# A change to a kernel

A Trainium2 kernel in raw Bass. Each change is traced through the code before it is run; then its result is given, and at the end why.

## The inputs

From the reference program:

~~~python
kernel_name = 'mk_gnn_preln_d2_gnn_r16_3212a0'
~~~

The reference program's inputs, by name, type and shape:

~~~text
x: float32 [6250, 16]
src: int32 [206250]
dst: int32 [206250]
edge_attr_16: float32 [206250, 16]
edge_type_230: int32 [206250]
L0_gnn_rel_weight: float32 [230, 16, 16]
L0_gnn_loop_weight: float32 [16, 16]
L0_gnn_rel_emb: float32 [230, 16]
L1_gnn_W_msg: float32 [16, 256]
L1_gnn_b_msg: float32 [256]
L1_gnn_W_attn: float32 [16, 256]
L1_gnn_b_attn: float32 [256]
~~~

## The kernel

This version passes the check below. Parts that the changes do not touch are left out, as marked.

~~~python
from contextlib import ExitStack
import concourse.bass as bass
from concourse import mybir
F32 = mybir.dt.float32
BF16 = mybir.dt.bfloat16
I32 = mybir.dt.int32
I16 = mybir.dt.int16
U32 = mybir.dt.uint32
ALU = mybir.AluOpType
ACT = mybir.ActivationFunctionType
AX = mybir.AxisListType
ds = bass.ds
N, D, E, R = 6250, 16, 206250, 230
PN = 125
C = N // PN
GP = 128
GC = -(-N // GP)
LASTP = N - (GC - 1) * GP
IO = D * D
BLK = 6
NBW = 8
S = BLK * NBW
MINB = 3
HALF = BLK // 2
NHW, MINH = 2 * NBW, 2 * MINB
NV = 128
# ... lines 27 to 29 left out
NW = 9 * WCH
KE = 6 * D + 4
HI, MID, LO = 0, 3 * D, 5 * D
# ... lines 33 to 35 left out
ROW = 110
NROW = E // ROW
# ... lines 38 to 43 stand in the diff
EPS = 1e-6
MIN_NORM = 1e-10
# ... lines 46 to 52 stand in the diff
            return ctx.enter_context(nc.sbuf_tensor(name, shape, dt))
        def sem(name):
            return ctx.enter_context(nc.semaphore(name))
        arena = sb("arena", [128, 2 * S * IO])
        def at(off, n, p=PN, dt=F32):
            v = arena[0:p, off:off + n]
            return v if dt is F32 else v.bitcast(dt)
# ... lines 60 to 70 left out
        src_sb = at(17300, EPP, dt=I32)
        htan6 = at(18960, C * KT // 2).bitcast(BF16).rearrange("p (c j k) -> p c j k", j=6, k=D + 1)
        winint, winpos = at(o, WCH, GC, I32), at(o + WCH, WCH, GC)
# ... lines 74 to 79 stand in the diff
            return at(o + NROW + (C + 1) * ROW + i * C * D, GC * D, GP).rearrange("p (c d) -> p c d", d=D)
# ... lines 81 to 87 stand in the diff
        tabtmp = stage[0:1, 4608:4608 + NW // 2].bitcast(I16)
        wraw, wres = stage[0:D + 1, 11100:11100 + 2 * IO], stage[0:D + 1, 11612:11612 + 2 * IO]
# ... lines 90 to 97 left out
        sl = work[0:GP, S * D:S * D + 6 * S].rearrange("p (j s) -> p j s", s=S)
        macc = work[0:GP, 0:BLK * IO].rearrange("p (s c) -> p s c", c=IO)
# ... lines 100 to 116 stand in the diff
        h2 = gtmp(4)
        lamsum = sb("lamsum", [GP, GC + 1])
        tabs = sb("tabs", [128, NW], I16)
        ident = sb("ident", [128, 128])
        identb = sb("identb", [128, 128], BF16)
        tri = sb("tri", [PN, PN])
        ones = sb("ones", [GP, GP])
# ... lines 124 to 130 stand in the diff
        iotaf = sb("iotaf", [GP, NV])
        firsts = sb("firsts", [PN, RPP])
        cnt = sb("cnt", [PN, C + 1])
        rowi = sb("rowi", [PN, C + 1], I32)
        start0 = sb("start0", [PN, C + 1])
        key = sb("key", [PN, C])
# ... lines 137 to 142 stand in the diff
        nrm = sb("nrm", [GP, 8, C])
        bstf = sb("bstf", [GP, 2])
        bst = sb("bst", [GP, 2], I32)
        rem = sb("rem", [GP, 2])
        keep = sb("keep", [GP, 2])
        keepbig = sb("keepbig", [GP, 2])
        blkidx = sb("blkidx", [GP, 2, S], I32)
# ... lines 150 to 161 stand in the diff
        psW = ctx.enter_context(nc.psum_tensor("psW", [128, 2, 1024], F32))
        psS = ctx.enter_context(nc.psum_tensor("psS", [128, 512], F32))
# ... lines 164 to 176 stand in the diff
        tgath, hgath = (m["tg0"], m["tg1"]), (m["hg0"], m["hg1"])
        block = ctx.enter_context(nc.Block())
        def bc(v, n):
            return v.unsqueeze(len(v.shape)).to_broadcast(list(v.shape) + [n])
# ... lines 181 to 183 left out
        def window(eng, k):
            v = eng.value_load(tabgn[:, ds(k, 1)], min_val=0, max_val=GC * NHW + NHW - 1)
            return v // NHW, v % NHW + 1
# ... lines 187 to 189 left out
        def _(sp):
            sp.dma_start(rec[:, :, 0:D], x.rearrange("(p c) d -> p c d", p=PN)).then_inc(m["x_in"], 16)
            sp.dma_start(dst_sb, dst.rearrange("(p e) -> p e", p=PN)).then_inc(m["dst_in"], 16)
            sp.wait_ge(m["wzero"], 1)
            sp.dma_start(relW[0:D, 0:RO].rearrange("i (r o) -> i r o", o=D), relw.rearrange("r i o -> i r o")).then_inc(m["relw_in"], 16)
            sp.dma_start(relW[D:D + 1, 0:RO], relemb.rearrange("(a r) o -> a (r o)", a=1)).then_inc(m["relw_in"], 16)
# ... lines 196 to 202 stand in the diff
            sp.wait_ge(m["rsplit"], 1)
            for j, part in enumerate((0, 1, 2, 0, 1, 0)):
                sp.dma_start(relW6[j * (D + 1):(j + 1) * (D + 1), :], rparts[:, part, :]).then_inc(m["relw6_in"], 16)
# ... lines 206 to 213 stand in the diff
                    sp.wait_ge(m["tbl_sb"], t * 8 + (4 * j + 4 + 2))
# ... lines 215 to 230 stand in the diff
            pool.memset(tri[:], 1.0).then_inc(m["init"], 1)
# ... lines 232 to 238 left out
            pool.wait_ge(m["firsts_ready"], 1)
            pool.dma_start(first_d.rearrange("(p c) -> p c", p=PN), firsts[:]).then_inc(m["firsts_dram"], 16)
# ... lines 241 to 243 left out
            for c in range(C + 1):
                pool.indirect_dma_start(out=dstblk[:, c, :], out_offset=None, in_=dst.rearrange("(r w) -> r w", w=ROW),
                                        in_offset=bass.IndirectOffsetOnAxis(ap=rowi[:, c:c + 1].bitcast(U32), axis=0)).then_inc(m["rows_in"], 16)
# ... lines 247 to 249 left out
            for c in range(C):
                pool.indirect_dma_start(out=info_d, out_offset=bass.IndirectOffsetOnAxis(ap=ranki[:, c:c + 1].bitcast(U32), axis=0),
                                        in_=rec[:, c, :], in_offset=None).then_inc(m["info_dram"], 16)
# ... lines 253 to 255 left out
            for a in (0, full // 2):
                pool.dma_start(info[:, a:a + full // 2, :],
                               info_d[a * GP:(a + full // 2) * GP, :].rearrange("(g p) w -> p g w", p=GP)).then_inc(m["info_in"], 16)
            pool.dma_start(info[0:LASTP, full, :], info_d[full * GP:N, :]).then_inc(m["info_in"], 16)
            pool.wait_ge(m["win_ready"], 16)
            pairs = pool.value_load(npair[0:1, 0:1], min_val=(GC + 1) // 2, max_val=NW // 2 - 2)
# ... lines 262 to 268 stand in the diff
            def pair_block(w, q):
                pool.wait_ge(m["bst_ready"], w + 1)
                pool.sem_inc(m["passed"], 1)
                pool.indirect_dma_start(out=blkidx[:, q, :], out_offset=None, in_=pairp_d.rearrange("(e a) -> e a", a=1),
                                        in_offset=bass.IndirectOffsetOnAxis(ap=bst[:, q:q + 1].bitcast(U32), axis=0)).then_inc(m["blk_in"], 16)
            def gather(rows, idx, q, b, n, done):
                for s in range(b * n, (b + 1) * n):
                    pool.indirect_dma_start(out=gath[:, q, s, :], out_offset=None, in_=rows,
                                            in_offset=bass.IndirectOffsetOnAxis(ap=idx[:, q, s:s + 1].bitcast(U32), axis=0)).then_inc(done[q], 16)
            pair_block(0, 0)
            with pool.Fori(0, pairs) as i:
                for q in range(2):
                    k = 2 * i + q
                    _, nh = window(pool, k)
                    pool.wait_ge(m["blk_in"], 16 * k + 16)
                    pool.wait_ge(m["l0_math"], k + 1)
                    pool.sem_inc(m["passed"], 1)
                    for b in range(MINH):
                        gather(table_d, blkidx, q, b, HALF, tgath)
                    if q:
                        pool.wait_ge(tgath[0], pool.snap(cum[0]) * (16 * HALF))
                        pool.sem_inc(m["passed"], 1)
                    else:
                        with pool.If(i > 0):
                            pool.wait_ge(tgath[1], pool.snap(cum[1]) * (16 * HALF))
                            pool.sem_inc(m["passed"], 1)
                    pair_block(k + 1, 1 - q)
                    for b in range(MINH, NHW):
                        with pool.If(nh > b):
                            gather(table_d, blkidx, q, b, HALF, tgath)
                    pool.reg_add(cum[q], cum[q], nh)
# ... lines 300 to 327 stand in the diff
                w = pool.snap(sent)
                pool.wait_ge(m["fin"], w + 1)
                pool.sem_inc(m["passed"], 1)
                with pool.If(w > 0):
                    pool.wait_ge(m["out_done"], w * 16)
                    pool.sem_inc(m["passed"], 1)
# ... lines 334 to 360 stand in the diff
        @block.tensor
        def _(pe):
# ... lines 363 to 389 left out
            nc.tensor.matmul(psS[0:PN, NV:2 * NV], tri[:], ncls, start=True, stop=True).then_inc(m["cls_ps"], 1)
# ... lines 391 to 397 left out
            pairs, nstep = steps(pe)
# ... lines 399 to 406 left out
            cumb, nhp = pe.alloc_register("cumBp"), pe.alloc_register("nhPrev")
# ... lines 408 to 414 stand in the diff
                    for j in range(8):
                        last = nc.tensor.transpose(psTb[0:KE, t % 3, j, 0:GP], efs[:, 8 * t + j, :], identb[0:GP, 0:GP])
                    last.then_inc(m["efT_ps"], 1)
# ... lines 418 to 423 left out
            def exp_sums(q, h):
                for s in range(h * HALF, (h + 1) * HALF):
                    nc.tensor.matmul(psS[0:GP, 0:IO], ident[0:GP, 0:GP], score[:, q, s, :], start=False, stop=False)
            def prod_sums(h):
# ... lines 428 to 434 stand in the diff
                for q in range(2):
                    k = 2 * i + q
                    _, nh = window(pe, k)
                    nb = blocks(nh)
                    tb, prev = pe.snap(cumb), pe.snap(nhp)
                    pe.wait_ge(m["efT_sb"], k * (S // 8) + (S // 8 + 3))
                    for h in range(NHW):
# ... lines 442 to 445 left out
                                weights(0, q, h, tb * 4)
# ... lines 447 to 457 stand in the diff
                            if h < MINH:
# ... lines 459 to 471 left out
            prev = pe.snap(nhp)
# ... lines 473 to 479 stand in the diff
            nc.scalar.activation(nrm[0:PN, 1, :], nrm[0:PN, 0, :], ACT.Sqrt).then_inc(m["std_ready"], 1)
# ... lines 481 to 483 left out
            nc.scalar.copy(rparts[:, 0, :], relW).then_inc(m["rhi_done"], 1)
            act.wait_ge(m["rres_done"], 1)
            nc.scalar.copy(rparts[:, 1, :], relW).then_inc(m["rmid_done"], 1)
# ... lines 487 to 494 left out
                        act.sem_inc(m["passed"], 1)
# ... lines 496 to 510 left out
            pairs = act.value_load(npair[0:1, 0:1], min_val=(GC + 1) // 2, max_val=NW // 2 - 2)
            with act.Fori(0, pairs) as i:
                for q in range(2):
# ... lines 514 to 517 left out
                    nc.scalar.activation(sl[:, 3, :], sl[:, 2, :], ACT.Tanh, scale=SQC).then_inc(m["th_ready"], 1)
# ... lines 519 to 522 left out
            act.wait_ge(m["hnorm"], 3)
# ... lines 524 to 552 stand in the diff
                        nc.scalar.activation(v, v, ACT.Exp).then_inc(m["exp_done"], 1)
                    with act.If(nh % 2 > 0):
                        act.wait_ge(m["sub_done"], tb + nb)
                        v = score[:, q, ds((nh - 1) // 2 * BLK, HALF), :]
                        nc.scalar.activation(v, v, ACT.Exp).then_inc(m["exp_done"], 1)
                    act.reg_add(cumb, cumb, nb)
        @block.vector
# ... lines 560 to 566 stand in the diff
            V.memset(urow[:, 0:IO], -BIG)
# ... lines 568 to 582 left out
            def tt(o, a, b, op):
                V.tensor_tensor(o, a, b, op)
                V.drain()
            def ts(o, a, s1, s2, op0, op1=None):
                if op1 is None:
                    V.tensor_scalar(o, a, s1, None, op0)
                else:
                    V.tensor_scalar(o, a, s1, s2, op0, op1)
                V.drain()
# ... lines 592 to 604 left out
            V.tensor_copy(firsts[:], dst_sb.rearrange("p (r w) -> p r w", w=ROW)[:, :, 0]).then_inc(m["firsts_ready"], 1)
# ... lines 606 to 630 left out
            V.tensor_tensor(relW, relW, rparts[:, 0, :], ALU.subtract)
# ... lines 632 to 637 stand in the diff
            V.tensor_copy(nodeid[:], nodei[:])
            V.tensor_copy(iotaf[:], iotai[:])
            V.drain()
            dve.wait_ge(m["firstrow_in"], 16)
# ... lines 642 to 645 left out
            ts(cnt[:], cnt[:], -1.0, 0.0, ALU.add, ALU.max)
# ... lines 647 to 652 stand in the diff
            V.drain()
# ... lines 654 to 725 left out
            V.tensor_copy(nidx[:, 0:GC - 1], info[:, 0:GC - 1, 2 * D + 2])
# ... lines 727 to 732 stand in the diff
            ts(col[:, 5:6], col[:, 5:6], -float(GC), None, ALU.add)
# ... lines 734 to 737 left out
            pairs, nstep = steps(dve)
# ... lines 739 to 759 left out
            deg = info[:, :, 2 * D + 1]
            def window_start(w, q, done):
                g, _ = window(dve, w)
                n = tabs[0:GP, ds(w, 1)]
                V.scalar_tensor_tensor(bstf[:, q:q + 1], n, float(S), start[:, ds(g, 1)], ALU.mult, ALU.add)
                V.scalar_tensor_tensor(rem[:, q:q + 1], n, -float(S), deg[:, ds(g, 1)], ALU.mult, ALU.add)
                V.tensor_scalar(keep[:, q:q + 1], n, 1.0, None, ALU.min)
                V.drain()
                V.tensor_scalar(keepbig[:, q:q + 1], keep[:, q:q + 1], -1.0, 2.0 * BIG, ALU.add, ALU.mult)
                V.tensor_scalar(bst[:, q:q + 1], bstf[:, q:q + 1], float(E), None, ALU.min)
                V.drain().then_inc(done, 1)
# ... lines 771 to 776 stand in the diff
                    k = 2 * i + q
                    G = gath[:, q, :, :]
                    g, nh = window(dve, k)
                    dve.reg_add(cum[q], cum[q], nh)
                    V.tensor_scalar(valid[:, q, :], iotaf[:, 0:S], rem[:, q:q + 1], None, ALU.is_lt)
                    if q:
                        dve.wait_ge(m["blk_in"], 16 * k)
                        dve.sem_inc(m["passed"], 1)
# ... lines 785 to 787 left out
                            dve.sem_inc(m["passed"], 1)
# ... lines 789 to 810 left out
                    V.tensor_tensor(numer[:, ds(g, 1), :].rearrange("p a d -> p (a d)"),
# ... lines 812 to 821 stand in the diff
            V.tensor_scalar(nrm[:, 0, 0:GC], deg[:, 0:GC], 1.0, None, ALU.max).then_inc(m["hnorm"], 1)
# ... lines 823 to 863 left out
            norm_relu(h2, xnew[:, 0:GC, :], gtmp(3), nrm[:, :, 0:GC], m["hnorm"], m["hnorm_out"], 3)
# ... lines 865 to 923 stand in the diff
                        hb = gath[:, q, ds(b * BLK + HALF * s, HALF), :]
                        V.tensor_tensor(dst_ap.rearrange("p s (i o) -> p s i o", o=D),
                                        psW[0:GP, s, 0:HALF * IO].rearrange("p (s i o) -> p s i o", i=D, o=D),
                                        bc(hb, D), ALU.mult).then_inc(m["w_free"], free)
# ... lines 928 to 930 left out
                        V.drain()
# ... lines 932 to 938 stand in the diff
                    with dve.If(odd > 0):
# ... lines 940 to 962 stand in the diff
                        for s in range(halves):
# ... lines 964 to 968 left out
                        V.tensor_tensor(pr, pr, blk.rearrange("p s c -> p (s c)"), ALU.mult).then_inc(m["q_ready"], 1)
# ... lines 970 to 972 left out
                        messages(last, 1)
# ... lines 974 to 981 stand in the diff
    import numpy as _np
# ... lines 983 to 991 left out
    scratch = [nc.dram_tensor(n, s, t, kind="Internal").ap() for n, s, t in (
# ... lines 993 to 997 left out
~~~

## The check

Each version is built for the chip and then run in the instruction-level simulator with its race detector on. The run must end, and the outputs must be finite and agree with the reference within bounds. A version can fail by a data race, a semaphore race, a deadlock, NaN or inf, wrong values, a read of memory that it has not written, or a refusal by the build. The simulator fills memory that was never written with NaN and refuses most reads of bytes that still belong to an earlier tile.

## Change 1, to the kernel above

~~~diff
--- before.py
+++ after.py
@@ -38,6 +38,9 @@
 RPP = NROW // PN
 EPP = E // PN
 INFO = 2 * D + 4
+ERP = E // PN
+ECH = 50
+CHR = ERP // ECH
 BIG = 2.0 ** 120
 CURV = 0.01
 SQC = 0.1
@@ -46,7 +49,8 @@
 BALL = 1e-5
 LN_EPS = 1e-5
 def build(nc, x, src, dst, efeat, etype, relw, loopw, relemb, wmsg, bmsg, wattn, battn, out, scratch):
-    table_d, srcp_d, pairp_d, efp_d, h2_d, first_d, info_d = scratch
+    table_d, srcp_d, pairp_d, _, h2_d, first_d, info_d = scratch
+    ef6_d = nc.dram_tensor("ef6", ((E + S) * KE,), BF16, kind="Internal").ap()
     ctx = ExitStack()
     with ctx:
         def sb(name, shape, dt=F32):
@@ -74,6 +78,9 @@
         winhot, winrel = at(o + 2 * WCH, WCH, GC), at(o + 3 * WCH, WCH, GC)
         lhs = at(21200, 3 * GP, GC).rearrange("p (j n) -> p j n", j=3)
         rec = at(22700, C * INFO).rearrange("p (c w) -> p c w", w=INFO)
+        efc = at(0, 2 * CHR * D).rearrange("p (q r d) -> p q r d", q=2, d=D)
+        efres = at(2 * CHR * D, CHR * D).rearrange("p (r d) -> p r d", d=D)
+        ef6 = at(3 * CHR * D, CHR * KE).bitcast(BF16).rearrange("p (q r k) -> p q r k", q=2, k=KE)
         def tmp(i):
             return at(o + NROW + (C + 1) * ROW + i * C * D, C * D).rearrange("p (c d) -> p c d", d=D)
         def gtmp(i):
@@ -81,7 +88,8 @@
         stage = sb("stage", [128, RING * BLK * IO + S * KE // 2 + S * GP])
         prod = stage[0:GP, 0:RING * BLK * IO]
         o2 = RING * BLK * IO
-        efs = stage[0:GP, o2:o2 + S * KE // 2].bitcast(BF16).rearrange("p (s k) -> p s k", k=KE)
+        efrow = stage[0:GP, o2:o2 + S * KE // 2].bitcast(BF16)
+        efs = efrow.rearrange("p (s k) -> p s k", k=KE)
         o2 += S * KE // 2
         efT = stage[0:KE, o2:o2 + S * GP].bitcast(BF16).rearrange("k (q s n) -> k q s n", q=2, n=GP)
         tabgn = stage[127:128, o2:o2 + NW // 2].bitcast(I16)
@@ -100,17 +108,14 @@
         def col256(j, n=1):
             return work[0:GP, BLK * IO + j * IO:BLK * IO + (j + n) * IO]
         mold, ratio = col256(0), col256(1)
-        mred = ratio
-        total = col256(2, 2).rearrange("p (a c) -> p a c", a=2)
-        mnew = col256(4, 2).rearrange("p (q c) -> p q c", q=2)
-        diff = col256(6, 2).rearrange("p (q c) -> p q c", q=2)
+        total = col256(2, 2)
+        mnew, diff = col256(4), col256(5)
         cfac = col256(8, 2).rearrange("p (q c) -> p q c", q=2)
         gath = sb("gath", [GP, 2, S, D])
         efraw = sb("efraw", [GP, 2, max(S * D, EPP // 2)])
         et_sb = efraw[0:PN, :, :].rearrange("p q n -> p (q n)")[:, 0:EPP].bitcast(I32)
         pair_sb = et_sb
-        efin = efraw[:, 0, 0:S * D].rearrange("p (s d) -> p s d", d=D)
-        efres = efraw[:, 1, 0:S * D].rearrange("p (s d) -> p s d", d=D)
+        carry = efraw[:, 0, 0:2 * IO]
         wst = sb("wst", [KE, 2 * IO], BF16)
         info = sb("info", [GP, GC + 1, INFO])
         xnew = sb("xnew", [GP, GC + 1, D])
@@ -124,7 +129,7 @@
         zero = sb("zero", [1, 512], BF16)
         urow = sb("urow", [1, 2 * IO], BF16)
         pad1 = sb("pad1", [1, D])
-        padrow = gath[0:1, 0, :, :].rearrange("p s d -> p (s d)")
+        padrow = gath[0:1, :, :, :].rearrange("p q s d -> p (q s d)")
         nodei = sb("nodei", [PN, C + 1], I32)
         nodeid = sb("nodeid", [PN, C + 1])
         iotai = sb("iotai", [GP, NV], I32)
@@ -137,6 +142,7 @@
         rank = sb("rank", [PN, C])
         ranki = sb("ranki", [PN, C], I32)
         nidx = sb("nidx", [GP, GC + 1], I32)
+        nidx1 = sb("nidx1", [GP, GC + 1], I32)
         col = sb("col", [GC, 8])
         npairf = sb("npairf", [GP, 1])
         npair = sb("npair", [GP, 1], I32)
@@ -150,12 +156,16 @@
         hidx = sb("hidx", [GP, 2, S], I32)
         valid = sb("valid", [GP, 2, S])
         wv = work[0:GP, 0:2 * WCH].rearrange("p (a n) -> p a n", a=2)
-        valid2 = sb("valid2", [GP, S])
+        winst = sb("winst", [GP, 2, 2])
+        winno = sb("winno", [GP, 2])
+        evalid = sb("evalid", [GP, S], I32)
+        ebst = sb("ebst", [GP, 2], I32)
+        erem = sb("erem", [GP, 2])
+        ekeep = sb("ekeep", [GP, 2])
+        ekeepbig = sb("ekeepbig", [GP, 2])
         npad = sb("npad", [GP, 1])
         lsum = sb("lsum", [GP, 1])
         nsum = sb("nsum", [GP, D])
-        gx = sb("gx", [GP, 2, D + 1])
-        gid = sb("gid", [GP, 2], I32)
         orow = sb("orow", [GP, 2, D])
         oidx = sb("oidx", [GP, 2], I32)
         ft = sb("ft", [GP, D])
@@ -164,13 +174,13 @@
         psT = ctx.enter_context(nc.psum_tensor("psT", [128, 12, 128], F32))
         psTb = psT[:, :, :].rearrange("p a n -> p (a n)").bitcast(BF16).rearrange("p (t s n) -> p t s n", t=3, n=128)
         names = ("x_in dst_in edges_in relw_in wts_in wzero pads_ready const var_ready std_ready htan_ready hT_ps hT_sb "
-                 "tbl_ps tbl_sb tbl_out0 tbl_out1 firsts_ready firsts_dram firstrow_in rows_ready rows_in "
-                 "cls_ready cls_ps pair_ready pair_out srcp_out efp_out pad_out "
+                 "srcp_ready tbl_ps tbl_sb tbl_out0 tbl_out1 firsts_ready firsts_dram firstrow_in rows_ready rows_in "
+                 "cls_ready cls_ps pair_ready pair_out srcp_out pad_out efc_in0 efc_in1 ef6_split ef6_out0 ef6_out1 "
                  "loop_ready rhi_done rres_done rmid_done rsplit relw6_in rec_ready info_dram info_in deg_T plan_col plan_ps "
                  "win_ready win_hot win_ps "
                  "passed tab_ready wraw_in wsplit win_iota loop_n loop_t "
                  "bst_ready blk_in tg0 tg1 l0_math n2_ready th_ready hnorm hnorm_out h2_ready h2_out "
-                 "bst1_ready src_in ef_in idx_ready hi_done res_done mid_done lo_done valid_in "
+                 "keep_ready src_in ef_in valid_in mold_ready tot_done carry_done "
                  "hg0 hg1 h_free efT_ps efT_sb w_ready w_free d_ready c_ready "
                  "sub_done exp_done q_ready q_free sum_done sum_read fin out_done init").split()
         m = {n: sem("s_" + n) for n in names}
@@ -196,7 +206,6 @@
             sp.dma_start(relW[0:D, RO:RO + D], loopw).then_inc(m["relw_in"], 16)
             sp.dma_start(src_sb, src.rearrange("(p e) -> p e", p=PN)).then_inc(m["edges_in"], 16)
             sp.dma_start(et_sb, etype.rearrange("(p e) -> p e", p=PN)).then_inc(m["edges_in"], 16)
-            sp.dma_start(srcp_d[0:E].rearrange("(a b) -> a b", b=250), src.rearrange("(a b) -> a b", b=250)).then_inc(m["srcp_out"], 16)
             for j, (wt, bias) in enumerate(((wattn, battn), (wmsg, bmsg))):
                 sp.dma_start(wraw[0:D, j * IO:(j + 1) * IO], wt).then_inc(m["wraw_in"], 16)
                 sp.dma_start(wraw[D:D + 1, j * IO:(j + 1) * IO], bias.rearrange("(a c) -> a c", a=1)).then_inc(m["wraw_in"], 16)
@@ -206,8 +215,12 @@
             sp.wait_ge(m["pads_ready"], 1)
             sp.dma_start(srcp_d[E:E + S].rearrange("(a b) -> a b", a=1), padrow[:, 0:S].bitcast(I32)).then_inc(m["pad_out"], 16)
             sp.dma_start(pairp_d[E:E + S].rearrange("(a b) -> a b", a=1), padrow[:, 0:S].bitcast(I32)).then_inc(m["pad_out"], 16)
-            sp.dma_start(efp_d[E * D:(E + S) * D].rearrange("(a b) -> a b", a=1), padrow).then_inc(m["pad_out"], 16)
-            sp.dma_start(h2_d[N:N + 1, :], pad1[:]).then_inc(m["pad_out"], 16)
+            for a in range(2):
+                sp.dma_start(ef6_d[E * KE + a * (S * KE // 2):E * KE + (a + 1) * (S * KE // 2)].rearrange("(a b) -> a b", a=1),
+                             padrow[:, 0:S * KE // 4].bitcast(BF16)).then_inc(m["pad_out"], 16)
+            sp.dma_start(h2_d[0:1, :], pad1[:]).then_inc(m["pad_out"], 16)
+            sp.wait_ge(m["srcp_ready"], 1)
+            sp.dma_start(srcp_d[0:E].rearrange("(p e) -> p e", p=PN), src_sb).then_inc(m["srcp_out"], 16)
             rows = table_d.rearrange("(p c r) d -> p c (r d)", p=PN, c=C)
             with sp.Fori(0, C // 2) as t:
                 for j in range(2):
@@ -215,16 +228,34 @@
                     for a, b in ((0, 112), (112, PN)):
                         sp.dma_start(rows[a:b, ds(2 * t + j, 1), :].rearrange("p a n -> p (a n)"),
                                      tbl[a:b, j, :]).then_inc(m[f"tbl_out{j}"], 16)
-            sp.dma_start(efp_d[0:E * D].rearrange("(a b) -> a b", b=1375),
-                         efeat.rearrange("e d -> (e d)").rearrange("(a b) -> a b", b=1375)).then_inc(m["efp_out"], 16)
             sp.wait_ge(m["wsplit"], 1)
             for j, part in enumerate((0, 1, 2, 0, 1, 0)):
                 sp.dma_start(wst[j * D:(j + 1) * D, :], wparts[0:D, part, :]).then_inc(m["wts_in"], 16)
             for part in range(3):
                 sp.dma_start(wst[6 * D + part:6 * D + part + 1, :], wparts[D:D + 1, part, :]).then_inc(m["wts_in"], 16)
             sp.dma_start(wst[KE - 1:KE, :], urow[:]).then_inc(m["wts_in"], 16)
-            sp.wait_ge(m["efp_out"], 16)
             sp.wait_ge(m["wts_in"], 16 * 10)
+            sp.wait_ge(m["tbl_out0"], 2 * 16 * (C // 2))
+            sp.wait_ge(m["tbl_out1"], 2 * 16 * (C // 2))
+            efrows = efeat.rearrange("(p c r) d -> p c (r d)", p=PN, c=ECH)
+            ef6rows = ef6_d[0:E * KE].rearrange("(p c n) -> p c n", p=PN, c=ECH)
+            def chunk_in(c, j):
+                sp.dma_start(efc[:, j, :, :].rearrange("p r d -> p (r d)"), efrows[:, c, :]).then_inc(m[f"efc_in{j}"], 16)
+            for j in range(2):
+                chunk_in(j, j)
+            def chunk_out(rows, j):
+                sp.dma_start(rows, ef6[:, j, :, :].rearrange("p r k -> p (r k)")).then_inc(m[f"ef6_out{j}"], 16)
+            with sp.Fori(0, ECH // 2 - 1) as t:
+                for j in range(2):
+                    sp.wait_ge(m["ef6_split"], t * 2 + (j + 1))
+                    chunk_out(ef6rows[:, ds(2 * t + j, 1), :].rearrange("p a n -> p (a n)"), j)
+                    sp.dma_start(efc[:, j, :, :].rearrange("p r d -> p (r d)"),
+                                 efrows[:, ds(2 * t + (j + 2), 1), :].rearrange("p a n -> p (a n)")).then_inc(m[f"efc_in{j}"], 16)
+            for j in range(2):
+                sp.wait_ge(m["ef6_split"], ECH - 1 + j)
+                chunk_out(ef6rows[:, ECH - 2 + j, :], j)
+            for j in range(2):
+                sp.wait_ge(m[f"ef6_out{j}"], 16 * (ECH // 2))
         @block.gpsimd
         def _(pool):
             pool.memset(ident[:], 0.0).then_inc(m["init"], 1)
@@ -262,7 +293,7 @@
             pool.wait_ge(m["tbl_out0"], 2 * 16 * (C // 2))
             pool.wait_ge(m["tbl_out1"], 2 * 16 * (C // 2))
             pool.wait_ge(m["pair_out"], 16)
-            pool.wait_ge(m["pad_out"], 16 * 4)
+            pool.wait_ge(m["pad_out"], 16 * 5)
             cum = [pool.alloc_register("cumP0"), pool.alloc_register("cumP1")]
             for r in cum:
                 pool.reg_mov(r, 0)
@@ -300,28 +331,51 @@
             pool.wait_ge(m["blk_in"], pairs * 32 + 16)
             pool.sem_inc(m["passed"], 1)
             pool.wait_ge(m["srcp_out"], 16)
-            pool.wait_ge(m["efp_out"], 16)
-            def edge_block(w, q, first=False):
-                pool.wait_ge(m["bst1_ready"], w + 1)
-                if not first:
-                    pool.wait_ge(m["res_done"], w)
-                pool.sem_inc(m["passed"], 1)
-                off = bass.IndirectOffsetOnAxis(ap=bst[:, q:q + 1].bitcast(U32), axis=0)
+            pool.wait_ge(m["ef6_out0"], 16 * (ECH // 2))
+            pool.wait_ge(m["ef6_out1"], 16 * (ECH // 2))
+            G = nc.gpsimd
+            def edge_start(w, q):
+                g, _ = window(pool, w)
+                G.tensor_copy(winst[:, q, :].unsqueeze(1), info[:, ds(g, 1), 2 * D:2 * D + 2])
+                G.tensor_copy(winno[:, q:q + 1], tabs[0:GP, ds(w, 1)])
+                G.drain()
+                G.tensor_scalar(erem[:, q:q + 1], winno[:, q:q + 1], -float(S), winst[:, q, 1:2], ALU.mult, ALU.add)
+                G.tensor_scalar(winst[:, q, 0:1], winno[:, q:q + 1], float(S), winst[:, q, 0:1], ALU.mult, ALU.add)
+                G.tensor_scalar(ekeep[:, q:q + 1], winno[:, q:q + 1], 1.0, None, ALU.min)
+                G.drain()
+                G.tensor_scalar(ekeepbig[:, q:q + 1], ekeep[:, q:q + 1], -1.0, 2.0 * BIG, ALU.add, ALU.mult)
+                G.tensor_scalar(ebst[:, q:q + 1], winst[:, q, 0:1], float(E), None, ALU.min)
+                G.drain().then_inc(m["keep_ready"], 1)
+            def src_block(q):
                 pool.indirect_dma_start(out=blkidx[:, q, :], out_offset=None, in_=srcp_d.rearrange("(e a) -> e a", a=1),
-                                        in_offset=off).then_inc(m["src_in"], 16)
-                pool.indirect_dma_start(out=efraw[:, 0, 0:S * D], out_offset=None, in_=efp_d.rearrange("(e d) -> e d", d=D),
-                                        in_offset=off).then_inc(m["ef_in"], 16)
-            edge_block(0, 0, first=True)
+                                        in_offset=bass.IndirectOffsetOnAxis(ap=ebst[:, q:q + 1].bitcast(U32), axis=0)).then_inc(m["src_in"], 16)
+            def edge_rows(q):
+                pool.indirect_dma_start(out=efrow, out_offset=None, in_=ef6_d.rearrange("(e k) -> e k", k=KE),
+                                        in_offset=bass.IndirectOffsetOnAxis(ap=ebst[:, q:q + 1].bitcast(U32), axis=0)).then_inc(m["ef_in"], 16)
+            def edge_ids(w, q):
+                pool.wait_ge(m["src_in"], 16 * w + 16)
+                G.tensor_scalar(evalid[:], iotaf[:, 0:S], erem[:, q:q + 1], None, ALU.is_lt)
+                G.drain()
+                G.tensor_tensor(hidx[:, q, :], blkidx[:, q, :], evalid[:], ALU.mult)
+                G.drain()
+            def edge_valid(w, q):
+                pool.wait_ge(m["ef_in"], 16 * w + 16)
+                G.tensor_scalar(efs[:, :, KE - 1], iotaf[:, 0:S], erem[:, q:q + 1], None, ALU.is_ge)
+                G.drain().then_inc(m["valid_in"], 1)
+            def carry_over(w, q):
+                pool.wait_ge(m["tot_done"], w + 1)
+                pool.wait_ge(m["c_ready"], w + 1)
+                G.tensor_tensor(carry.rearrange("p (a c) -> p a c", a=2), total.rearrange("p (a c) -> p a c", a=2),
+                                cfac[:, q, :].unsqueeze(1).to_broadcast([GP, 2, IO]), ALU.mult).then_inc(m["carry_done"], 1)
+            edge_start(0, 0)
+            src_block(0)
+            edge_rows(0)
             pool.wait_ge(m["h2_ready"], 1)
             for c in range(GC):
-                pool.indirect_dma_start(out=h2_d, out_offset=bass.IndirectOffsetOnAxis(ap=nidx[:, c:c + 1].bitcast(U32), axis=0),
-                                        in_=h2[:, c, :], in_offset=None, bounds_check=N - 1, oob_is_err=False).then_inc(m["h2_out"], 16)
-            def residue(w):
-                pool.wait_ge(m["hi_done"], w + 1)
-                nc.gpsimd.tensor_tensor(efres, efin, efs[:, :, HI:HI + D], ALU.subtract).then_inc(m["res_done"], 1)
-            def last_part(w):
-                pool.wait_ge(m["mid_done"], w + 1)
-                nc.gpsimd.tensor_tensor(efs[:, :, LO:LO + D], efres, efs[:, :, MID:MID + D], ALU.subtract).then_inc(m["lo_done"], 1)
+                pool.indirect_dma_start(out=h2_d, out_offset=bass.IndirectOffsetOnAxis(ap=nidx1[:, c:c + 1].bitcast(U32), axis=0),
+                                        in_=h2[:, c, :], in_offset=None, bounds_check=N, oob_is_err=False).then_inc(m["h2_out"], 16)
+            edge_ids(0, 0)
+            edge_valid(0, 0)
             sent = pool.alloc_register("sent")
             pool.reg_mov(sent, 0)
             def scatter(q):
@@ -334,27 +388,50 @@
                 pool.indirect_dma_start(out=out, out_offset=bass.IndirectOffsetOnAxis(ap=oidx[:, q:q + 1].bitcast(U32), axis=0),
                                         in_=orow[:, q, :], in_offset=None, bounds_check=N - 1, oob_is_err=False).then_inc(m["out_done"], 16)
                 pool.reg_add(sent, sent, 1)
+            for r in cum:
+                pool.reg_mov(r, 0)
             pool.wait_ge(m["h2_out"], 16 * GC)
             with pool.Fori(0, pairs) as i:
                 for q in range(2):
                     k = 2 * i + q
                     _, nh = window(pool, k)
-                    pool.wait_ge(m["idx_ready"], k + 1)
                     pool.wait_ge(m["h_free"], k + 1)
                     pool.sem_inc(m["passed"], 1)
-                    residue(k)
-                    edge_block(k + 1, 1 - q)
                     for b in range(MINH):
                         gather(h2_d, hidx, q, b, HALF, hgath)
-                        if b == MINH // 2 - 1:
-                            last_part(k)
+                        if b == 1:
+                            pool.wait_ge(m["mold_ready"], k + 1)
+                            edge_start(k + 1, 1 - q)
+                            src_block(1 - q)
+                        if b == 2:
+                            if q:
+                                edge_valid(k, q)
+                            else:
+                                with pool.If(i > 0):
+                                    edge_valid(k, q)
                     for b in range(MINH, NHW):
                         with pool.If(nh > b):
                             gather(h2_d, hidx, q, b, HALF, hgath)
+                    if q:
+                        pool.wait_ge(hgath[0], pool.snap(cum[0]) * (16 * HALF))
+                        pool.sem_inc(m["passed"], 1)
+                    else:
+                        with pool.If(i > 0):
+                            pool.wait_ge(hgath[1], pool.snap(cum[1]) * (16 * HALF))
+                            pool.sem_inc(m["passed"], 1)
+                    pool.reg_add(cum[q], cum[q], nh)
+                    edge_ids(k + 1, 1 - q)
+                    pool.wait_ge(m["efT_ps"], k * (S // 8) + (S // 8))
+                    edge_rows(1 - q)
+                    if q:
+                        carry_over(k - 1, 0)
+                    else:
+                        with pool.If(i > 0):
+                            carry_over(k - 1, 1)
                     with pool.If(i > 0):
                         scatter(q)
-            residue(2 * pairs)
-            last_part(2 * pairs)
+            edge_valid(2 * pairs, 0)
+            carry_over(2 * pairs - 1, 1)
             for q in range(2):
                 scatter(q)
             pool.wait_ge(m["out_done"], pairs * 32)
@@ -408,7 +485,6 @@
             pe.reg_mov(cumb, 0)
             pe.reg_mov(nhp, 0)
             def transposes(w):
-                pe.wait_ge(m["lo_done"], w + 1)
                 pe.wait_ge(m["valid_in"], w + 1)
                 for t in range(S // 8):
                     pe.wait_ge(m["efT_sb"], w * (S // 8) + (t + 1))
@@ -428,7 +504,9 @@
                 for s in range(HALF):
                     c0 = (h % (2 * RING) * HALF + s) * IO
                     nc.tensor.matmul(psS[0:GP, IO:2 * IO], ident[0:GP, 0:GP], prod[:, c0:c0 + IO], start=False, stop=False)
-            def close_sums():
+            def close_sums(w):
+                pe.wait_ge(m["carry_done"], w + 1)
+                nc.tensor.matmul(psS[0:GP, :], ident[0:GP, 0:GP], carry, start=False, stop=False)
                 nc.tensor.matmul(psS[0:GP, :], zero[:, 0:GP], zero[:], start=False, stop=True).then_inc(m["sum_done"], 1)
             transposes(0)
             with pe.Fori(0, pairs) as i:
@@ -447,11 +525,12 @@
                         with pe.If(prev > h):
                             exp_sums(1 - q, h)
                     with pe.If(prev > 0):
-                        close_sums()
+                        close_sums(k - 1)
                     for h in range(2):
                         weights(IO, q, h, tb * 4 + nb * 2)
                     transposes(k + 1)
                     pe.wait_ge(m["sum_read"], k + 1)
+                    pe.wait_ge(m["tot_done"], k + 1)
                     nc.tensor.matmul(psS[0:GP, :], zero[:, 0:GP], zero[:], start=True, stop=False)
                     for b in range(NBW):
                         for h in range(2 * b + 2, min(2 * b + 4, NHW)):
@@ -473,7 +552,7 @@
             for h in range(NHW):
                 with pe.If(prev > h):
                     exp_sums(1, h)
-            close_sums()
+            close_sums(2 * pairs - 1)
         @block.scalar
         def _(act):
             act.wait_ge(m["var_ready"], 1)
@@ -524,29 +603,31 @@
             nc.scalar.activation(nrm[:, 1, 0:GC], nrm[:, 0, 0:GC], ACT.Sqrt).then_inc(m["hnorm_out"], 1)
             cumb = act.alloc_register("cumBa")
             act.reg_mov(cumb, 0)
-            def split(w):
-                act.wait_ge(m["ef_in"], 16 * w + 16)
-                nc.scalar.copy(efs[:, :, HI:MID].rearrange("p s (t d) -> p s t d", d=D),
-                               efin.unsqueeze(2).to_broadcast([GP, S, 3, D])).then_inc(m["hi_done"], 1)
-                act.wait_ge(m["res_done"], w + 1)
-                nc.scalar.copy(efs[:, :, MID:LO].rearrange("p s (t d) -> p s t d", d=D),
-                               efres.unsqueeze(2).to_broadcast([GP, S, 2, D])).then_inc(m["mid_done"], 1)
             def copies(w, q):
                 for t in range(S // 8):
                     act.wait_ge(m["efT_ps"], w * (S // 8) + (t + 1))
                     nc.scalar.copy(efT[:, q, 8 * t:8 * t + 8, 0:GP], psTb[0:KE, t % 3, :, 0:GP]).then_inc(m["efT_sb"], 1)
-            split(0)
+            act.wait_ge(m["d_ready"], 1)
             copies(0, 0)
             with act.Fori(0, pairs) as i:
                 for q in range(2):
                     k = 2 * i + q
-                    split(k + 1)
-                    copies(k + 1, 1 - q)
+                    act.wait_ge(m["keep_ready"], k + 1)
+                    nc.scalar.activation(mold, mnew, ACT.Identity, bias=ekeepbig[:, q:q + 1],
+                                         scale=ekeep[:, q:q + 1]).then_inc(m["mold_ready"], 1)
                     _, nh = window(act, k)
                     nb = blocks(nh)
                     tb = act.snap(cumb)
-                    act.wait_ge(m["d_ready"], k + 1)
-                    nc.scalar.activation(cfac[:, q, :], diff[:, q, :], ACT.Exp).then_inc(m["c_ready"], 1)
+                    act.wait_ge(m["d_ready"], k + 2)
+                    nc.scalar.activation(cfac[:, q, :], diff, ACT.Exp).then_inc(m["c_ready"], 1)
+                    if q:
+                        act.wait_ge(m["sum_done"], k)
+                        nc.scalar.copy(total, psS[0:GP, :]).then_inc(m["tot_done"], 1)
+                    else:
+                        with act.If(i > 0):
+                            act.wait_ge(m["sum_done"], k)
+                            nc.scalar.copy(total, psS[0:GP, :]).then_inc(m["tot_done"], 1)
+                    copies(k + 1, 1 - q)
                     with act.Fori(0, nh // 2) as b:
                         act.wait_ge(m["sub_done"], tb + b + 1)
                         v = score[:, q, ds(b * BLK, BLK), :]
@@ -560,7 +641,7 @@
         def _(dve):
             V = nc.vector
             for name, n in (("tbl_sb", 2), ("l0_math", 2), ("h_free", 2), ("efT_sb", 3), ("w_free", 2), ("q_free", RING),
-                            ("sum_read", 1)):
+                            ("sum_read", 1), ("tot_done", 1), ("mold_ready", 1)):
                 dve.sem_inc(m[name], n)
             V.memset(relW[:, RO:RO + D], 0.0)
             V.drain().then_inc(m["wzero"], 1)
@@ -632,6 +713,8 @@
             V.drain().then_inc(m["rres_done"], 1)
             dve.wait_ge(m["edges_in"], 32)
             V.scalar_tensor_tensor(pair_sb, src_sb, float(R), et_sb, ALU.mult, ALU.add).then_inc(m["pair_ready"], 1)
+            V.drain()
+            V.tensor_scalar(src_sb, src_sb, 1.0, None, ALU.add).then_inc(m["srcp_ready"], 1)
             dve.wait_ge(m["rmid_done"], 1)
             V.tensor_tensor(rparts[:, 2, :], relW, rparts[:, 1, :], ALU.subtract)
             V.drain().then_inc(m["rsplit"], 1)
@@ -647,6 +730,7 @@
             V.tensor_copy(rowi[:], cnt[:]).then_inc(m["rows_ready"], 1)
             dve.wait_ge(m["hT_ps"], (C + 7) // 8)
             dve.wait_ge(m["rows_in"], 16 * (C + 1))
+            dve.wait_ge(m["srcp_out"], 16)
             tt(less, dstblk, bc(nodeid[:], ROW), ALU.is_lt)
             row_sum(start0[:], less)
             V.scalar_tensor_tensor(start0[:], cnt[:], float(ROW), start0[:], ALU.mult, ALU.add)
@@ -727,6 +811,9 @@
             V.tensor_copy(nidx[:, GC - 1:GC + 1], npad[:, :].to_broadcast([GP, 2]))
             V.drain()
             V.tensor_copy(nidx[0:LASTP, GC - 1:GC], info[0:LASTP, GC - 1, 2 * D + 2:2 * D + 3])
+            V.drain()
+            V.tensor_scalar(nidx1[:], nidx[:], 1.0, None, ALU.add)
+            V.tensor_scalar(info[:, :, 2 * D + 3], info[:, :, 2 * D + 1], 1.0, None, ALU.min)
             ts(col[:, 5:6], nodeid[0:GC, 0:1], 1.0 / C, None, ALU.mult)
             ts(col[:, 5:6], col[:, 5:6], MAGIC, None, ALU.add)
             ts(col[:, 5:6], col[:, 5:6], -MAGIC, None, ALU.add)
@@ -771,6 +858,22 @@
             cum = [dve.alloc_register("cumV0"), dve.alloc_register("cumV1")]
             for r in cum:
                 dve.reg_mov(r, 0)
+            def split_chunk(t, j):
+                dve.wait_ge(m[f"efc_in{j}"], t * 16 + 16)
+                raw = efc[:, j, :, :]
+                V.tensor_copy(ef6[:, j, :, HI:MID].rearrange("p r (t d) -> p r t d", d=D),
+                              raw.unsqueeze(2).to_broadcast([PN, CHR, 3, D]))
+                V.drain()
+                tt(efres, raw, ef6[:, j, :, HI:HI + D], ALU.subtract)
+                V.tensor_copy(ef6[:, j, :, MID:LO].rearrange("p r (t d) -> p r t d", d=D),
+                              efres.unsqueeze(2).to_broadcast([PN, CHR, 2, D]))
+                V.drain()
+                V.tensor_tensor(ef6[:, j, :, LO:LO + D], efres, ef6[:, j, :, MID:MID + D], ALU.subtract)
+                V.drain().then_inc(m["ef6_split"], 1)
+            dve.wait_ge(m["tbl_out0"], 2 * 16 * (C // 2))
+            dve.wait_ge(m["tbl_out1"], 2 * 16 * (C // 2))
+            V.memset(ef6[:, :, :, 6 * D:6 * D + 3], 1.0)
+            V.memset(ef6[:, :, :, KE - 1:KE], 0.0)
             window_start(0, 0, m["bst_ready"])
             with dve.Fori(0, pairs) as i:
                 for q in range(2):
@@ -812,10 +915,13 @@
                                     numer[:, ds(g, 1), :].rearrange("p a d -> p (a d)"), nsum[:], ALU.add)
                     V.tensor_tensor(lamsum[:, ds(g, 1)], lamsum[:, ds(g, 1)], lsum[:], ALU.add)
                     V.drain()
+                    with dve.If(i < ECH // 2):
+                        with dve.If(i > 0):
+                            dve.wait_ge(m[f"ef6_out{q}"], i * 16)
+                            dve.sem_inc(m["passed"], 1)
+                        split_chunk(i, q)
             dve.wait_ge(m["blk_in"], pairs * 32 + 16)
             dve.sem_inc(m["passed"], 1)
-            window_start(0, 0, m["bst1_ready"])
-            window_start(1, 1, m["bst1_ready"])
             A, B, T = gtmp(0), gtmp(1), gtmp(2)
             X0, Y = info[:, 0:GC, 0:D], info[:, 0:GC, D:2 * D]
             n0, n1, n2, n3, n4, n5 = (nrm[:, j, 0:GC] for j in (2, 3, 4, 5, 6, 7))
@@ -865,59 +971,43 @@
             V.drain().then_inc(m["h2_ready"], 1)
             V.memset(mnew, 0.0)
             V.memset(total, 0.0)
-            V.drain()
+            V.drain().then_inc(m["d_ready"], 1)
             sent = dve.alloc_register("sentV")
             dve.reg_mov(sent, 0)
             cumb, cumh = dve.alloc_register("cumBv"), dve.alloc_register("cumHv")
-            dve.reg_mov(cumb, 0)
-            dve.reg_mov(cumh, 0)
-            for r in cum:
+            code, gprev = dve.alloc_register("codeV"), dve.alloc_register("gPrevV")
+            for r in cum + [cumb, cumh, gprev]:
                 dve.reg_mov(r, 0)
-            def edge_ids(w, q):
-                dve.wait_ge(m["src_in"], 16 * w + 16)
-                ts(valid[:, q, :], iotaf[:, 0:S], rem[:, q:q + 1], None, ALU.is_lt)
-                V.scalar_tensor_tensor(valid2[:], blkidx[:, q, :], -float(N), valid[:, q, :], ALU.add, ALU.mult)
-                V.drain()
-                V.tensor_scalar(hidx[:, q, :], valid2[:], float(N), None, ALU.add)
-                V.drain().then_inc(m["idx_ready"], 1)
-            def edge_valid(w, q):
-                V.tensor_copy(efs[:, :, 6 * D:6 * D + 3], bc(valid[:, q, :], 3))
-                V.tensor_scalar(efs[:, :, KE - 1], valid[:, q, :], -1.0, 1.0, ALU.mult, ALU.add)
-                V.drain().then_inc(m["valid_in"], 1)
-            def finish(q, n):
-                dve.wait_ge(m["c_ready"], n)
-                tt(total, total, cfac[:, q, :].unsqueeze(1).to_broadcast([GP, 2, IO]), ALU.mult)
+            def next_code(k):
+                dve.reg_mov(code, dve.value_load(tabgn[:, ds(k, 1)], min_val=0, max_val=GC * NHW + NHW - 1))
+            def finish(q, n, k):
                 dve.wait_ge(m["sum_done"], n)
-                V.tensor_tensor(total, total, psS[0:GP, :].rearrange("p (a c) -> p a c", a=2), ALU.add)
+                V.reciprocal(ratio, psS[0:GP, 0:IO])
+                if k is not None:
+                    next_code(k)
+                V.drain()
+                V.tensor_tensor(ratio, ratio, psS[0:GP, IO:2 * IO], ALU.mult)
                 V.drain().then_inc(m["sum_read"], 1)
-                V.reciprocal(ratio, total[:, 0, :])
-                V.drain()
-                tt(ratio, ratio, total[:, 1, :], ALU.mult)
                 row_sum(ft[:], ratio.rearrange("p (i o) -> p o i", o=D))
-                V.scalar_tensor_tensor(orow[:, q, :], ft[:], gx[:, q, D:D + 1], gx[:, q, 0:D], ALU.mult, ALU.add)
-                V.tensor_copy(oidx[:, q:q + 1], gid[:, q:q + 1])
+                g = dve.snap(gprev, min_val=0, max_val=GC)
+                V.scalar_tensor_tensor(orow[:, q, :], ft[:], info[:, ds(g, 1), 2 * D + 3],
+                                       xnew[:, ds(g, 1), :].rearrange("p a d -> p (a d)"), ALU.mult, ALU.add)
+                V.tensor_copy(oidx[:, q:q + 1], nidx[:, ds(g, 1)])
                 V.drain().then_inc(m["fin"], 1)
             def row_free():
                 dve.reg_add(sent, sent, 16)
                 dve.wait_ge(m["out_done"], dve.snap(sent))
                 dve.sem_inc(m["passed"], 1)
-            edge_ids(0, 0)
-            edge_valid(0, 0)
+            next_code(0)
             with dve.Fori(0, pairs) as i:
                 for q in range(2):
                     k = 2 * i + q
-                    edge_ids(k + 1, 1 - q)
-                    g, nh = window(dve, k)
+                    v = dve.snap(code, min_val=0, max_val=GC * NHW + NHW - 1)
+                    g, nh = v // NHW, v % NHW + 1
                     nb = blocks(nh)
                     last, odd = (nh - 1) // 2, nh % 2
                     tb, th = dve.snap(cumb), dve.snap(cumh)
                     dve.reg_add(cum[q], cum[q], nh)
-                    V.tensor_scalar(mold, mnew[:, 1 - q, :], keep[:, q:q + 1], keepbig[:, q:q + 1], ALU.mult, ALU.add)
-                    V.tensor_copy(gx[:, q, 0:D], xnew[:, ds(g, 1), :].rearrange("p a d -> p (a d)"))
-                    V.tensor_scalar(gx[:, q, D:D + 1], deg[:, ds(g, 1)], 1.0, None, ALU.min)
-                    V.tensor_copy(gid[:, q:q + 1], nidx[:, ds(g, 1)])
-                    V.drain()
-                    window_start(k + 2, q, m["bst1_ready"])
                     dve.wait_ge(hgath[q], dve.snap(cum[q]) * (16 * HALF))
                     def times_h(dst_ap, b, s, at0, free=1):
                         dve.wait_ge(m["w_ready"], at0 + (s + 1))
@@ -932,7 +1022,6 @@
                     scores(0)
                     scores(1)
                     V.tensor_tensor(macc, score[:, q, 0:BLK, :], score[:, q, BLK:2 * BLK, :], ALU.max)
-                    edge_valid(k + 1, 1 - q)
                     with dve.Fori(2, nh // 2) as b:
                         scores(b)
                         V.tensor_tensor(macc, macc, score[:, q, ds(b * BLK, BLK), :], ALU.max)
@@ -940,23 +1029,28 @@
                         scores(last, 1)
                         V.tensor_tensor(macc[:, 0:HALF, :], macc[:, 0:HALF, :], score[:, q, ds(last * BLK, HALF), :], ALU.max)
                     V.drain()
-                    V.tensor_reduce(mred, macc.rearrange("p s c -> p c s"), AX.X, ALU.max)
+                    tt(macc[:, 0:HALF, :], macc[:, 0:HALF, :], macc[:, HALF:BLK, :], ALU.max)
+                    dve.wait_ge(m["mold_ready"], k + 2)
+                    V.tensor_tensor(macc[:, 0, :], macc[:, 0, :], macc[:, 1, :], ALU.max)
+                    V.tensor_tensor(macc[:, 2, :], macc[:, 2, :], mold, ALU.max)
                     V.drain()
-                    tt(mnew[:, q, :], mred, mold, ALU.max)
-                    V.tensor_tensor(diff[:, q, :], mold, mnew[:, q, :], ALU.subtract).then_inc(m["d_ready"], 1)
+                    tt(mnew, macc[:, 0, :], macc[:, 2, :], ALU.max)
+                    V.tensor_tensor(diff, mold, mnew, ALU.subtract).then_inc(m["d_ready"], 1)
                     if q:
                         with dve.If(i > 0):
                             row_free()
-                        finish(0, k)
+                        finish(0, k, k + 1)
                     else:
                         with dve.If(i > 1):
                             row_free()
                         with dve.If(i > 0):
-                            finish(1, k)
+                            finish(1, k, k + 1)
+                        with dve.Else():
+                            next_code(1)
                     def messages(b, halves=2):
                         n = halves * HALF
                         blk = score[:, q, ds(b * BLK, n), :]
-                        V.tensor_tensor(blk, blk, mnew[:, q, :].unsqueeze(1).to_broadcast([GP, n, IO]),
+                        V.tensor_tensor(blk, blk, mnew.unsqueeze(1).to_broadcast([GP, n, IO]),
                                         ALU.subtract).then_inc(m["sub_done"], 1)
                         dve.wait_ge(m["q_free"], tb + b + 1)
                         par = (b % RING) * (BLK * IO)
@@ -974,8 +1068,9 @@
                     V.drain().then_inc(m["h_free"], 1)
                     dve.reg_add(cumb, cumb, nb)
                     dve.reg_add(cumh, cumh, nh)
+                    dve.reg_mov(gprev, g)
             row_free()
-            finish(1, pairs * 2)
+            finish(1, pairs * 2, None)
 _INS = ["x", "src", "dst", "edge_attr_16", "edge_type_230", "L0_gnn_rel_weight", "L0_gnn_loop_weight", "L0_gnn_rel_emb",
         "L1_gnn_W_msg", "L1_gnn_b_msg", "L1_gnn_W_attn", "L1_gnn_b_attn"]
 def kernel(**inputs):
~~~

### Trace

1. Hunks in order.
- Constants ERP=1650, ECH=50, CHR=33.
- DRAM: `ef6_d`, (E+S)*100 bf16, replaces the use of `efp_d`.
- Arena: `efc`, `efres`, `ef6`. Stage: `efrow`, a flat view of `efs`.
- `work`: `total`, `mnew`, `diff` are re-laid, `mred` goes. `carry` sits in `efraw`, and `padrow` grows.
- New small tiles: `nidx1`, `winst`, `winno`, `evalid`, `ebst`, `erem`, `ekeep`, `ekeepbig`. `valid2`, `gx`, `gid` go.
- Semaphores: adds srcp_ready, efc_in0/1, ef6_split, ef6_out0/1, keep_ready, mold_ready, tot_done, carry_done; drops efp_out, bst1_ready, idx_ready, hi/res/mid/lo_done.
- SP: pads, `srcp_d` from `src_sb`, chunk streaming.
- Pool: window starts, ids, validity, carry.
- PE: the carry enters psS. ACT: `mold`, `total`. DVE: `split_chunk`, max tree, `finish`, `next_code`.

2. Sizes. `efc` is 0..1056, `efres` 1056..1584, and `ef6` 3300 words to 4884, which is 6600 bf16 = 2*33*100. `tmp`/`gtmp` start at o+1875+5610, above 4884 for any nonnegative o. Both the chunk loads and the `ef6` memsets wait for all `tbl_out`. Other low-arena users are left out. The new small tiles are well under 1 KiB, partly offset by removals.

3. Chunk protocol. SP preloads chunks 0 and 1. At t=0, j=0 it waits ef6_split>=1, stores chunk 0 and loads chunk 2. The middle trip t=12, j=1 waits 26, stores 25 and loads 27. The last loop trip t=23, j=1 waits 48, stores 47, loads 49. The tail waits 49 and 50. DVE takes `i < 25`; `min_val=(GC+1)//2` is 25, so all 50 splits happen. It waits efc_in{j} >= 16t+16 with the next load on that semaphore issued only after split t, so an early partial increment cannot satisfy it. `ef6_out{q}` >= 16i precedes rewriting a slot. Pool waits 400 on each, equal to 25*16.

4. Does this stream block SP? It first waits wsplit and wts_in. The producer of wsplit is left out. The waits on tbl_out have the same values Pool already used.

5. `srcp`: DVE adds 1 in `src_sb` after a drain behind the pair operation, then increments srcp_ready. SP needs rsplit and pads_ready earlier; rsplit comes before DVE's `dve.wait_ge(m["srcp_out"], 16)`. No cycle is visible there; the pads_ready producer is left out.

6. Pads: two ef6 DMAs of 2400 bf16 each make 4800 = S*KE, from 1200 words of a 1536-word `padrow`. With srcp, pairp and h2 there are five, matching `16 * 5`. Node ids shift by one: row 0 is the pad, `nidx1` writes 1..N, bound N. `hidx = (src+1)*valid` gives 0 for invalid slots, so the pad row is gathered. The products stay far below 2^24.

7. Invalid slots can now carry ones in the bias columns. Column KE-1 becomes 1 through `is_ge`, so the attention weight is about -BIG, multiplied by the pad row as before. The exp is 0 and the finite message vanishes. The extra bias is absorbed.

8. Pool slot reuse at iteration k. `edge_start(k+1,1-q)` rewrites `ekeep[1-q]`, read by ACT at k-1. It waits mold_ready >= k+1, which is 1 initial plus k ACT increments, so that read is done. `ebst[1-q]` was last read by DMAs whose src_in and ef_in were awaited in the earlier `edge_ids` and `edge_valid`. `hidx[1-q]` is rewritten after hgath[1-q] reaches its whole cumulative count. Drains separate the dependent Pool operations, and each Q7 core handles its own partitions.

9. `efrow` is overwritten after efT_ps >= 6k+6, all six groups of transposes of window k. The validity write waits ef_in, and PE waits valid_in. Windows: 0 before the loop, k=0 skipped by `i > 0`, k=1 onward inside, 2*pairs after. Counts agree with `transposes`. The first `edge_rows(0)` now comes before h2_ready; does layer 0 still use that stage range? The visible layer-0 scratch is in `work`, whose placement is left out.

10. `mold`: ACT iteration k reads `mnew` after d_ready >= k+1 (initial 1, then the preceding trip's k+1). DVE waits mold_ready >= k+2 before using `mold` and rewriting `mnew`. The `diff` overwrite is also behind this, because ACT is a strict FIFO and exp(diff) of k-1 precedes `mold` of k.

11. Arithmetic: slots 0..2 against 3..5, then 0 with 1 and 2 with `mold`, a drain, then the final max covers all six and `mold`. First window: keep 0, `mold`=-2BIG, cfac=exp(a huge negative)=0. No inf arises. The carry starts at 0.

12. Carry numbers. ACT iteration w copies the sum through w-1, making tot_done w+1. `carry_over(w)` waits tot_done w+1 and c_ready w+1. At w=0 tot_done is already 1 from the early `sem_inc`; does that let `total` be read before its memset? c_ready>=1 needs d_ready>=2, after the memset's drain, so it closes. `carry` is rewritten only after sum_done w, behind the PE read. `total` at w+1 waits sum_done w+1, which follows carry_done w+1. `cfac[q]` at k is behind sum_done k-1, hence carry_done k-1, the reader of window k-2.

13. Deadlock. PE at k waits carry_done k. Pool reaches `carry_over(k-1)` in iteration k, after h_free k+1 (DVE done through k-2), efT_ps 6k+6 (PE at k-1), and ACT's `total` and cfac at k-1. ACT at k-1 needs diff(k-1) and close_sums(k-2), both ahead of transposes(k). Transposes(k), in PE k-1, needs `edge_valid(k)` in Pool k, which needs only DVE k-2 and ACT's `mold` of k-1. Scatter at k waits fin k-1, made by DVE k-1 after sum_done k-1. Tail: `edge_valid(2*pairs,0)` precedes `carry_over(2*pairs-1,1)`, matching PE's last transposes then close. No cycle.

14. psS: PE's next start waits sum_read and tot_done, so neither reader meets a write. Both readers, however, are released by the same sum_done: `nc.scalar.copy(total, psS[0:GP, :])` and `V.reciprocal(ratio, psS[0:GP, 0:IO])`. Nothing orders them. The Trainium skill (PSUM) says ScalarE and VectorE reads of one bank and quadrant at once raise PSUM_COLLISION on hardware. It is a pair of reads, so no value race exists; only a bank-conflict check covering reads would report it. This stays open as the main doubt.

15. `finish`: `gprev` holds the previous window's group, set by `reg_mov(gprev, g)` at the end of the trip. `next_code(k+1)` runs once a trip, through the Else branch at k=0, and `v` is snapped before the rewrite. Column 2D+3 is min(deg,1), written before its first read. Operands are legal: each VectorE operation has one PSUM input, and Pool touches only SBUF.

16. Weighing: counts, slots and arithmetic close. The riskiest new access is the Pool carry between `total` and psS; `pe.wait_ge(m["carry_done"], w + 1)` closes it. Remaining doubts are the unordered psS reads, then the left-out stage and arena users. The forecast is a pass, with a bank conflict the first alternative.

Verdict before the run: it passes the check (chance of passing: 68 in 100).

### Result

The version failed with a data race.

~~~text
PsumBankConflict: PSUM bank conflict (core 0): Activation READ(psS) and the earlier DVE READ(psS) both use PSUM bank 4, partitions 0-31, and nothing orders them: the earlier instruction is DVE instruction #1715 and engine Activation is only synchronized with DVE instructions through #1714.
Prior Instruction I-5331 : DVE Reciprocal wait:S[s_sum_done]>=R[DVE_tmp_5327] out=[dt.float32@work_set+1792:[[4096, 128], [1, 256]]] in=[dt.float32@psS_set:[[512, 128], [1, 256]]] 
Current Instruction I-3884 : ACT TensorCopy wait:S[s_sum_done]>=R[Activation_tmp_3743] out=[dt.float32@work_set+2048:[[4096, 128], [1, 512]]] in=[dt.float32@psS_set:[[512, 128], [1, 512]]]  update:S[s_tot_done]++1
~~~

## Trying a fix

Step 14 found it: `V.reciprocal(ratio, psS[0:GP, 0:IO])` is DVE #1715, and the ACT TensorCopy writing `total` knows DVE only through #1714. ACT must wait for `sum_read`, already counted after both DVE reads, in both branches.

~~~diff
--- before.py
+++ after.py
@@ -623,8 +623,10 @@
                     if q:
                         act.wait_ge(m["sum_done"], k)
+                        act.wait_ge(m["sum_read"], k + 1)
                         nc.scalar.copy(total, psS[0:GP, :]).then_inc(m["tot_done"], 1)
                     else:
                         with act.If(i > 0):
                             act.wait_ge(m["sum_done"], k)
+                            act.wait_ge(m["sum_read"], k + 1)
                             nc.scalar.copy(total, psS[0:GP, :]).then_inc(m["tot_done"], 1)
                     copies(k + 1, 1 - q)
~~~

`sum_read` starts at 1 and gains one per `finish`, so k + 1 means that both DVE reads of window k-1's sums are over. PE restarts psS only after `tot_done`. The new risk is a cycle: `finish` at k may wait for the scatter of window k-3, in Pool iteration k-1, which needs `total` only from ACT iteration k-2. That closes. A later fault hidden by this stop is the larger risk. Chance of passing: 85 in 100.

The patched version passed the check.

The pass confirms the ordering by `sum_read` in both branches; the patched version was not run on a chip. The patch cures the fault. ACT's copy no longer overlaps the two PSUM reads of `finish`; the rest of `finish`, after `sum_read` is counted, may still overlap it. ACT's later `copies(k + 1, 1 - q)` now also waits behind those two reads and the `row_free` before them. With the added wait, ACT's `sum_done` wait and PE's `sum_read` wait are implied, so both could go.

## Why change 1 failed

The deciding rule comes from the Trainium skill (PSUM): two engines may not access one bank and quadrant at once, two reads included. Before the change DVE was the only reader of the sums in psS, and `sum_read` held PE back until it had read them. A chip would be harmed when the reads overlap: the skill reports an error status and mostly wrong data for colliding readers. This kernel was not run on a chip.

The trace in hindsight. Step 14 went wrong only in its weighing. It found the exact pair and wrote "Nothing orders them", then set it aside with "It is a pair of reads, so no value race exists; only a bank-conflict check covering reads would report it." The page it cited says that colliding reads mostly return wrong data, so values are at risk on a chip too. The check runs with the race detector on, and its result counts this bank conflict between two reads as a data race.

Step 16 then kept it as a remaining doubt and ranked the Pool carry as the riskiest access, although nothing printed separated the two readers. The fault should have been ranked first and a failure by a data race forecast. Steps 12 and 13, on the carry and on cycles, hold, and the pass of the patched version showed no second fault.

To carry over. When a change moves a PSUM read to another engine or adds one there, check that the two readers are ordered against each other as well as against TensorE: two reads released by the same semaphore count can collide in one bank and quadrant.
